# A change to a kernel

A Trainium2 kernel in raw Bass. Each change is traced through the code before it is run; then its result is given, and at the end why.

## The inputs

The reference program's inputs, by name, type and shape:

~~~text
x: float32 [32, 512, 56, 56]
L0_conv_fc_w: float32 [32, 512]
L0_conv_abn_g: float32 [32]
L0_conv_abn_b: float32 [32]
L0_conv_abn_m: float32 [32]
L0_conv_abn_v: float32 [32]
L0_conv_ch_w: float32 [512, 32]
L0_conv_ch_b: float32 [512]
L0_conv_fl_w: float32 [512, 32]
L0_conv_fl_b: float32 [512]
L0_conv_kn_w: float32 [4, 32]
L0_conv_kn_b: float32 [4]
L0_conv_weight: float32 [4, 512, 512]
L0_conv_bn_g: float32 [512]
L0_conv_bn_b: float32 [512]
L0_conv_bn_m: float32 [512]
L0_conv_bn_v: float32 [512]
~~~

## The kernel

This version passes the check below.

~~~python
import concourse.bass as bass
from concourse import mybir
from contextlib import ExitStack
P = 128
GROUP = 16
HIDDEN = 32
KERNELS = 4
CHUNKS = 7
RING = 2 * CHUNKS
BANKS = 7
X_SCALE = 256.0
W_TOP = 2.0 ** 15
GN_EPS = 1e-5
BN_EPS = 1e-5
def columns(ct):
    sizes = [("fc", ct * HIDDEN), ("heads", (2 * ct + KERNELS) * (HIDDEN + 1)),
             ("bn_v", ct), ("abn_v", HIDDEN), ("abn_g", HIDDEN), ("abn_b", HIDDEN), ("abn_m", HIDDEN),
             ("bn_g", ct), ("bn_b", ct), ("bn_m", ct), ("ident", P)]
    at, where = 0, {}
    for name, n in sizes:
        where[name] = (at, at + n)
        at += n
    return where, at
class Turn:
    def __init__(self, engine, i):
        self.engine, self.i, self.known = engine, i, {}
    def at(self, per_turn, c):
        if isinstance(self.i, int):
            return self.i * per_turn + c
        if per_turn not in self.known:
            self.known[per_turn] = self.engine.snap(self.i * per_turn)
        return self.known[per_turn] + c
def build(nc, x, wt, par, out):
    f32, f16 = mybir.dt.float32, mybir.dt.float16
    ALU, ACT, AX = mybir.AluOpType, mybir.ActivationFunctionType, mybir.AxisListType
    B, C, HW = x.shape
    CT = C // P
    COLS = HW // CHUNKS
    TURNS = B // 2
    HEADS = 2 * CT + KERNELS
    where, n_par = columns(CT)
    x_d = x.rearrange("b (t p) n -> b p t n", p=P)
    out_d = out.rearrange("b (t p) n -> b p t n", p=P)
    ctx = ExitStack()
    with ctx:
        def sb(name, shape, dt=f32):
            return ctx.enter_context(nc.sbuf_tensor(name, shape, dt))
        def sem(name):
            return ctx.enter_context(nc.semaphore(name))
        xs = sb("x_ring", [P, 2, CT, HW])
        xn = sb("x_norm", [P, 2, CT, COLS])
        xhi = sb("x_hi", [P, 2, CT, COLS], f16)
        xlo = sb("x_lo", [P, 2, CT, COLS], f16)
        y = sb("y", [P, 2, CT, COLS])
        w = sb("weight", [P, CT, KERNELS, CT, P])
        mix = sb("mixed_weight", [P, CT, CT, P])
        whi = sb("w_hi", [P, 2, CT, CT, P], f16)
        wlo = sb("w_lo", [P, 2, CT, CT, P], f16)
        pa = sb("params", [P, n_par])
        ones = sb("ones", [P, P])
        bst = sb("chunk_stats", [P, 2, CT, CHUNKS, 6])
        SQ = 32
        mv = sb("mean_var", [P, SQ // 2, 2])
        turned = sb("turned_mean_var", [P, SQ])
        group_sum = sb("group_sums", [P, 2, SQ // GROUP])
        back = sb("group_mean_rows", [P, 2, SQ // GROUP, GROUP])
        away = sb("turned_deviation", [P, SQ])
        spread = sb("turned_spread", [P, SQ])
        grouped = sb("group_mean_var", [P, 2, SQ // 2, 2])
        gm = sb("group_mean", [P, CT])
        dev = sb("mean_deviation", [P, CT])
        ve = sb("var_eps", [P, CT])
        ln = sb("ln_var", [P, CT])
        r0 = sb("rstd_guess", [P, CT])
        tmp = sb("newton", [P, CT])
        rstd = sb("rstd", [P, CT])
        nscale = sb("norm_scale", [P, 2, CT])
        nbias = sb("norm_bias", [P, 2, CT])
        pooled = sb("pooled", [P, CT])
        fcp = sb("fc_pooled", [P, CT, HIDDEN])
        fcs = sb("fc_sums", [P, HIDDEN])
        hid = sb("hidden", [P, HIDDEN + 1])
        prod = sb("head_products", [P, HEADS, HIDDEN + 1])
        fca = sb("fc_scaled", [P, CT, HIDDEN])
        hbias = sb("hidden_bias", [P, HIDDEN])
        z = sb("logits", [P, HEADS])
        kmax = sb("kernel_max", [P, 1])
        ez = sb("exp_logits", [P, HEADS])
        sig = sb("sigmoids", [P, 2 * CT])
        ksum = sb("kernel_sum", [P, 1])
        katt = sb("kernel_att", [P, KERNELS])
        catt = sb("channel_att_scaled", [P, CT])
        oscale = sb("out_scale", [P, 2, CT])
        V36 = CT + HIDDEN
        v_all = sb("bn_vars", [P, V36])
        ln_all = sb("bn_ln", [P, V36])
        r_all = sb("bn_guess", [P, V36])
        t_all = sb("bn_newton", [P, V36])
        rs_all = sb("bn_rstd", [P, V36])
        inv = sb("bn_scale", [P, CT])
        arow = sb("abn_scale", [P, HIDDEN])
        obias = sb("out_bias", [P, CT])
        wsum = sb("weight_abs_sums", [P, CT])
        wsum1 = sb("weight_abs_sum", [P, 1])
        wtop = sb("weight_top", [1, 1])
        wall = sb("weight_top_all", [P, 1])
        wscale = sb("weight_scale", [P, 1])
        acc = [ctx.enter_context(nc.psum_tensor(f"product_{k}", [P, 512], f32)) for k in range(BANKS)]
        small = ctx.enter_context(nc.psum_tensor("small", [P, 512], f32))
        hid_p = small[:, 256:256 + HIDDEN]
        top_row, top_all = small[0:1, 64:64 + P], small[:, 200:201]
        BLOCK_W = KERNELS * CT * P
        xn_free = xn[:, :, :, :].rearrange("p a t n -> p (a t n)")[:, 0:BLOCK_W]
        xhi0 = whi[:, 1].rearrange("p o t c -> p (o t c)")[:, 0:CT * COLS].rearrange("p (t n) -> p t n", t=CT)
        xlo0 = wlo[:, 1].rearrange("p o t c -> p (o t c)")[:, 0:CT * COLS].rearrange("p (t n) -> p t n", t=CT)
        xn0 = y[:, 1]
        awake = ones[:, :].bitcast(f16)
        def by_block(tile):
            return tile[:, :, :, :].rearrange("p o t c -> p o (t c)")
        def p_(name):
            return pa[:, where[name][0]:where[name][1]]
        def ring(slot):
            u, n = divmod(slot, CHUNKS)
            return xs[:, u, :, n * COLS:(n + 1) * COLS]
        params_in = sem("params_in")
        weight_in = [sem(f"weight_in_{o}") for o in range(CT)]
        piece_in = [sem(f"piece_in_{j}") for j in range(4 * CT)]
        tile_stats = sem("tile_stats")
        chunk_in = [sem(f"chunk_in_{k}") for k in range(RING)]
        chunk_out = [sem(f"chunk_out_{k}") for k in range(RING)]
        order = sem("vector_order")
        stats_done = sem("stats_done")
        wsum_ready = sem("wsum_ready")
        catt_ready = sem("catt_ready")
        oscale_ready = sem("oscale_ready")
        first_w_ready = sem("first_w_ready")
        wtop_ready = sem("wtop_ready")
        const_ready = sem("const_ready")
        means_ready = sem("means_ready")
        mv_clear = sem("mv_clear")
        var_ready = sem("var_ready")
        norm_ready = sem("norm_ready")
        pooled_ready = sem("pooled_ready")
        logits_ready = sem("logits_ready")
        att_ready = sem("att_ready")
        mix_ready = sem("mix_ready")
        first_mix_ready = sem("first_mix_ready")
        wlo_ready = sem("wlo_ready")
        lo_ready = sem("lo_ready")
        add_done = sem("add_done")
        ln_ready = sem("ln_ready")
        guess_ready = sem("guess_ready")
        exp_ready = sem("exp_ready")
        mix0_ready = sem("mix0_ready")
        whi_ready = sem("whi_ready")
        abs_done = sem("abs_done")
        first_whi_ready = sem("first_whi_ready")
        xn_ready = sem("xn_ready")
        hi_ready = sem("hi_ready")
        evac_done = sem("evac_done")
        bn_order = sem("bn_order")
        bn_vars_ready = sem("bn_vars_ready")
        bn_guess_ready = sem("bn_guess_ready")
        bn_ready = sem("bn_ready")
        fca_ready = sem("fca_ready")
        xn0_ready = sem("xn0_ready")
        first_hi_ready = sem("first_hi_ready")
        first_mix0_ready = sem("first_mix0_ready")
        residual_in = sem("residual_in")
        tail_biased = sem("tail_biased")
        tail_done = [sem(f"tail_done_{t}") for t in range(CT)]
        tail_out = [sem(f"tail_out_{t}") for t in range(CT)]
        mm_done = sem("mm_done")
        top_moved = sem("top_moved")
        hid_done = sem("hid_done")
        block = ctx.enter_context(nc.Block())
        NORM_AHEAD, SPLIT_AHEAD = 2, 1
        EARLY_ADDS = CHUNKS
        PIECES = [(0, 0, 1), (0, 1, 3), (0, 3, 5), (0, 5, 7), (1, 0, 2), (1, 2, 4), (1, 4, 6), (1, 6, 7),
                  (2, 0, 1), (2, 1, 3), (2, 3, 5), (2, 5, 7), (3, 0, 2), (3, 2, 4), (3, 4, 6), (3, 6, 7)]
        @block.sync
        def _(sp):
            def load(b, slot):
                n = slot % CHUNKS
                sp.dma_start(ring(slot), x_d[b, :, :, n * COLS:(n + 1) * COLS]).then_inc(chunk_in[slot], 16)
            for j, (t, n, end) in enumerate(PIECES):
                cols = slice(n * COLS, end * COLS)
                sp.dma_start(xs[:, 0, t, cols], x_d[0, :, t, cols]).then_inc(piece_in[j], 16)
            sp.dma_start(pa[:, :], par).then_inc(params_in, 16)
            for o in range(CT):
                sp.dma_start(w[:, o], wt[:, o]).then_inc(weight_in[o], 16)
            for slot in range(CHUNKS, RING):
                load(1, slot)
            def refill(s):
                if s < 2:
                    sp.wait_ge(first_hi_ready, CT * (s + 1))
                if s == 0:
                    sp.wait_ge(xn0_ready, CT)
                else:
                    sp.wait_ge(xn_ready, s + 1)
                load(2, s)
            def product_alone(s):
                sp.wait_ge(evac_done, BANKS + CT * (s + 1))
                sp.dma_start(out_d[0, :, :, s * COLS:(s + 1) * COLS], y[:, s % 2]).then_inc(chunk_out[s], 16)
            def first_half():
                refill(0)
                refill(1)
                refill(2)
                product_alone(0)
                product_alone(1)
                for s in range(3, CHUNKS):
                    refill(s)
                    product_alone(s - 1)
                product_alone(CHUNKS - 1)
            def body(i, last, first=False):
                turn = Turn(sp, i)
                if first:
                    first_half()
                for s in range(EARLY_ADDS if first else 0, RING - 1 if last else RING):
                    n = s % CHUNKS
                    b = 2 * i + s // CHUNKS
                    sp.wait_ge(add_done, turn.at(2 * RING, 4 + 2 * (s + 1)))
                    sp.dma_start(out_d[b, :, :, n * COLS:(n + 1) * COLS], ring(s)).then_inc(chunk_out[s], 16)
                    if not last:
                        sp.wait_ge(chunk_out[s], turn.at(16, 16))
                        load(b + 2, s)
            body(0, False, True)
            with sp.Fori(1, TURNS - 1) as i:
                body(i, False)
            body(TURNS - 1, True)
            for t in range(CT):
                sp.wait_ge(tail_done[t], 1)
                sp.dma_start(out_d[B - 1, :, t, (CHUNKS - 1) * COLS:], ring(RING - 1)[:, t]).then_inc(tail_out[t], 16)
            for s in range(RING):
                sp.wait_ge(chunk_out[s], 16 * (TURNS if s < RING - 1 else TURNS - 1))
            for t in range(CT):
                sp.wait_ge(tail_out[t], 16)
        @block.scalar
        def _(act):
            def norm(turn, f, t, fresh=False):
                u = f // CHUNKS % 2
                if t == 0:
                    act.wait_ge(norm_ready, turn.at(2, f // CHUNKS + 1))
                    if not fresh:
                        act.wait_ge(lo_ready, turn.at(RING, f - 1))
                ins = nc.scalar.activation(xn[:, f % 2, t], ring(f % RING)[:, t], ACT.Identity,
                                           bias=nbias[:, u, t:t + 1], scale=nscale[:, u, t:t + 1])
                if t == CT - 1:
                    ins.then_inc(xn_ready, 1)
            def split(turn, f):
                act.wait_ge(xn_ready, turn.at(RING, f + 1))
                nc.scalar.activation(xhi[:, f % 2], xn[:, f % 2], ACT.Copy).then_inc(hi_ready, 1)
            def evacuate(turn, s, t, first):
                k = 4 * s + t
                u = s // CHUNKS
                act.wait_ge(mm_done, turn.at(4 * RING, k + 1))
                if first and s < 2 + EARLY_ADDS:
                    if s >= 2 and t == 0:
                        act.wait_ge(chunk_out[s - 2], 16)
                elif t % 2 == 0:
                    act.wait_ge(add_done, turn.at(2 * RING, 2 * s + t // 2 + 1))
                nc.scalar.activation(y[:, s % 2, t], acc[k % BANKS][:, 0:COLS], ACT.Identity,
                                     bias=obias[:, t:t + 1], scale=oscale[:, u, t:t + 1]).then_inc(evac_done, 1)
            def guess(turn, b):
                act.wait_ge(var_ready, turn.at(2, b + 1))
                nc.scalar.activation(ln[:, :], ve[:, :], ACT.Ln).then_inc(ln_ready, 1)
                act.wait_ge(ln_ready, turn.at(2, b + 2))
                nc.scalar.activation(r0[:, :], ln[:, :], ACT.Exp, scale=-0.5).then_inc(guess_ready, 1)
            def exponentials(turn, b):
                act.wait_ge(logits_ready, turn.at(2, b + 1))
                nc.scalar.activation(ez[:, :], z[:, :], ACT.Exp, scale=-1.0).then_inc(exp_ready, 1)
            def first_mix(turn, b):
                act.wait_ge(att_ready, turn.at(2, b + 1))
                if b or not isinstance(turn.i, int):
                    act.wait_ge(wlo_ready, turn.at(2, b))
                nc.scalar.activation(by_block(mix), w[:, :, 0].rearrange("p o t c -> p o (t c)"), ACT.Copy,
                                     scale=katt[:, 0:1]).then_inc(mix0_ready, 1)
            def split_weight(turn, b):
                act.wait_ge(mix_ready, turn.at(2, b))
                for t in range(CT):
                    nc.scalar.activation(whi[:, b % 2, :, t], mix[:, :, t], ACT.Copy,
                                         scale=catt[:, t:t + 1]).then_inc(whi_ready, 1)
            def top(o):
                act.wait_ge(weight_in[o], 16)
                if o:
                    act.wait_ge(abs_done, o)
                nc.scalar.activation(xn_free, w[:, o].rearrange("p k t c -> p (k t c)"), ACT.Abs,
                                     accum_out=wsum[:, o:o + 1]).then_inc(abs_done, 1)
            def first_hi(s, t):
                if s == 0 and t == 0:
                    act.wait_ge(norm_ready, 1)
                nc.scalar.activation(xhi0[:, t] if s == 0 else xhi[:, 1, t], ring(s)[:, t], ACT.Identity,
                                     bias=nbias[:, 0, t:t + 1], scale=nscale[:, 0, t:t + 1]).then_inc(first_hi_ready, 1)
            def mix_first(o):
                if o == 1:
                    act.wait_ge(att_ready, 1)
                nc.scalar.activation(mix[:, o], w[:, o, 0], ACT.Copy,
                                     scale=katt[:, 0:1]).then_inc(first_mix0_ready, 1)
            def weight_hi(o):
                if o == 0:
                    act.wait_ge(catt_ready, 1)
                act.wait_ge(first_mix_ready, o + 1)
                for t in range(CT):
                    nc.scalar.activation(whi[:, 0, o, t], mix[:, o, t], ACT.Copy,
                                         scale=catt[:, t:t + 1]).then_inc(first_whi_ready, 1)
            act.preload_act_table_set("natural_log_exp_and_others")
            act.sem_inc(evac_done, BANKS)
            act.sem_inc(ln_ready, 1)
            act.sem_inc(guess_ready, 1)
            act.sem_inc(whi_ready, CT)
            act.sem_inc(mix0_ready, 1)
            act.sem_inc(xn_ready, 1)
            act.sem_inc(hi_ready, 2)
            start = Turn(act, 0)
            act.wait_ge(bn_vars_ready, 1)
            nc.scalar.activation(ln_all[:, :], v_all[:, :], ACT.Ln).then_inc(bn_guess_ready, 1)
            act.wait_ge(bn_guess_ready, 1)
            nc.scalar.activation(r_all[:, :], ln_all[:, :], ACT.Exp, scale=-0.5).then_inc(bn_guess_ready, 1)
            guess(start, 0)
            top(0)
            top(1)
            exponentials(start, 0)
            top(2)
            mix_first(1)
            first_hi(0, 0)
            top(3)
            mix_first(2)
            first_hi(0, 1)
            first_hi(0, 2)
            first_hi(0, 3)
            weight_hi(0)
            weight_hi(1)
            for t in range(CT):
                first_hi(1, t)
            mix_first(3)
            weight_hi(2)
            weight_hi(3)
            act.wait_ge(abs_done, CT)
            for t in range(CT):
                norm(start, 1, t, True)
            for t in range(CT):
                norm(start, 2, t, True)
            split(start, 2)
            act.wait_ge(oscale_ready, 1)
            def body(i, last, first=False):
                turn = Turn(act, i)
                early = {"guess": (3, 3), "exp": (4, 2), "mix": (4, 2), "split": (5, 3)}
                usual = {"guess": (3, 0), "exp": (4, 0), "mix": (4, 1), "split": (5, 2)}
                for s in range(RING):
                    n, b = s % CHUNKS, s // CHUNKS + 1
                    prepare = not (last and b == 2)
                    at = early if first and b == 1 else usual
                    for t in range(CT):
                        if t == 0 and not (first and s < 2) and not (last and s + SPLIT_AHEAD >= RING):
                            split(turn, s + SPLIT_AHEAD)
                        if not (last and s == RING - 1):
                            evacuate(turn, s, t, first)
                        if last and s == RING - 2:
                            nc.scalar.activation(ring(s + 1)[:, t], ring(s + 1)[:, t], ACT.Identity,
                                                 bias=obias[:, t:t + 1]).then_inc(tail_biased, 1)
                        if not (first and s == 0) and not (last and s + NORM_AHEAD >= RING):
                            norm(turn, s + NORM_AHEAD, t)
                        if prepare:
                            if (n, t) == at["guess"]:
                                guess(turn, b)
                            if (n, t) == at["exp"]:
                                exponentials(turn, b)
                            if (n, t) == at["mix"]:
                                first_mix(turn, b)
                            if (n, t) == at["split"]:
                                split_weight(turn, b)
            body(0, False, True)
            with act.Fori(1, TURNS - 1) as i:
                body(i, False)
            body(TURNS - 1, True)
        @block.vector
        def _(dve):
            done = [0]
            def step(ins):
                done[0] += 1
                ins.then_inc(order, 1)
            def after(turn, younger=0):
                dve.wait_ge(order, turn.at(2 * STEPS, done[0] - younger))
            STEPS = 28 + CT
            def stats(turn, f, t):
                if t == 0:
                    loads_before = f // RING + (1 if f % RING >= CHUNKS else 0)
                    dve.wait_ge(chunk_in[f % RING], turn.at(16, 16 * loads_before))
                ins = nc.vector.bn_stats(bst[:, f // CHUNKS % 2, t, f % CHUNKS], ring(f % RING)[:, t])
                if t == CT - 1:
                    ins.then_inc(stats_done, 1)
            def piece_stats(j):
                t, n, end = PIECES[j]
                dve.wait_ge(piece_in[j], 16)
                for n in range(n, end):
                    ins = nc.vector.bn_stats(bst[:, 0, t, n], ring(n)[:, t])
                    if t == CT - 1:
                        ins.then_inc(stats_done, 1)
                    elif n == CHUNKS - 1:
                        ins.then_inc(tile_stats, 1)
                if end < CHUNKS:
                    return
                if t == CT - 1:
                    stats_complete(start, 0)
                else:
                    dve.wait_ge(tile_stats, t + 1)
                    if t == 0:
                        dve.wait_ge(mv_clear, 2)
                ins = nc.vector.bn_aggr(mv[:, t], bst[:, 0, t].rearrange("p c k -> p (c k)"))
                if t == CT - 1:
                    ins.then_inc(means_ready, 1)
            def split(turn, f):
                dve.wait_ge(hi_ready, turn.at(RING, f + 1))
                nc.vector.tensor_tensor(xlo[:, f % 2], xn[:, f % 2], xhi[:, f % 2], ALU.subtract).then_inc(lo_ready, 1)
            def add(turn, s, half):
                dve.wait_ge(evac_done, turn.at(4 * RING, BANKS + 4 * s + 2 * half + 2))
                two = slice(2 * half, 2 * half + 2)
                nc.vector.tensor_tensor(ring(s)[:, two], ring(s)[:, two], y[:, s % 2, two], ALU.add).then_inc(add_done, 1)
            def newton(turn, r, guess_, v, t):
                step(nc.vector.tensor_tensor(t, guess_, guess_, ALU.mult))
                after(turn)
                step(nc.vector.tensor_tensor(t, t, v, ALU.mult))
                after(turn)
                step(nc.vector.tensor_scalar(t, t, -0.5, 1.5, ALU.mult, ALU.add))
                after(turn)
                step(nc.vector.tensor_tensor(r, guess_, t, ALU.mult))
                after(turn)
            def stats_complete(turn, b):
                dve.wait_ge(stats_done, turn.at(RING, CHUNKS * (b + 1)))
            def channel_means(turn, b):
                for t in range(CT):
                    ins = nc.vector.bn_aggr(mv[:, t], bst[:, b % 2, t].rearrange("p c k -> p (c k)"))
                ins.then_inc(means_ready, 1)
            def halves(tile):
                return tile.rearrange("p (g c) -> p g c", c=GROUP)
            def group_mean(turn, b):
                dve.wait_ge(means_ready, turn.at(2, b + 1))
                step(nc.vector.transpose(turned[:, :], mv[:, :, :].rearrange("p t k -> p (t k)")))
                after(turn)
                step(nc.vector.reduce_sum(group_sum[:, 0], halves(turned[:, :]), AX.X))
                after(turn)
                step(nc.vector.tensor_scalar(back[:, 0], group_sum[:, 0].unsqueeze(2).to_broadcast([P, SQ // GROUP, GROUP]),
                                             1.0 / GROUP, None, ALU.mult))
                after(turn)
            def group_var(turn, b):
                step(nc.vector.tensor_tensor(away[:, :], turned[:, :], back[:, 0].rearrange("p g c -> p (g c)"), ALU.subtract))
                after(turn)
                step(nc.vector.tensor_tensor(spread[:, :], away[:, :], away[:, :], ALU.mult))
                after(turn)
                step(nc.vector.reduce_sum(group_sum[:, 1], halves(spread[:, :]), AX.X))
                after(turn)
                step(nc.vector.tensor_scalar(back[:, 1], group_sum[:, 1].unsqueeze(2).to_broadcast([P, SQ // GROUP, GROUP]),
                                             1.0 / GROUP, None, ALU.mult))
                after(turn)
                step(nc.vector.transpose(grouped[:, :, :, :].rearrange("p j t k -> p (j t k)"),
                                         back[:, :, :, :].rearrange("p j g c -> p (j g c)")))
                after(turn)
                nc.vector.scalar_tensor_tensor(out=ve[:, :], in0=grouped[:, 0, 0:CT, 1], scalar=GN_EPS,
                                               in1=grouped[:, 1, 0:CT, 0], op0=ALU.add,
                                               op1=ALU.add).then_inc(var_ready, 1)
                step(nc.vector.tensor_tensor(dev[:, :], mv[:, 0:CT, 0], grouped[:, 0, 0:CT, 0], ALU.subtract))
                step(nc.vector.tensor_copy(gm[:, :], grouped[:, 0, 0:CT, 0]))
            def norms(turn, b):
                u = b % 2
                dve.wait_ge(guess_ready, turn.at(2, b + 2))
                newton(turn, rstd[:, :], r0[:, :], ve[:, :], tmp[:, :])
                step(nc.vector.tensor_tensor(pooled[:, :], dev[:, :], rstd[:, :], ALU.mult))
                step(nc.vector.tensor_scalar(nscale[:, u], rstd[:, :], X_SCALE, None, ALU.mult))
                after(turn, 1)
                step(nc.vector.tensor_tensor(fcp[:, :, :], fca[:, :, :],
                                             pooled[:, :].unsqueeze(2).to_broadcast([P, CT, HIDDEN]), ALU.mult))
                after(turn)
                nc.vector.tensor_reduce(fcs[:, :], fcp[:, :, :].rearrange("p t a -> p a t"), AX.X,
                                        ALU.add).then_inc(pooled_ready, 1)
                nc.vector.scalar_tensor_tensor(out=nbias[:, u], in0=gm[:, :], scalar=-1.0, in1=nscale[:, u],
                                               op0=ALU.mult, op1=ALU.mult).then_inc(norm_ready, 1)
            def logits(turn, b):
                dve.wait_ge(hid_done, turn.at(2, b + 1))
                step(nc.vector.tensor_tensor(hid[:, 0:HIDDEN], hid_p, hbias[:, :], ALU.add))
                after(turn)
                step(nc.vector.scalar_tensor_tensor(out=prod[:, :, :],
                                                    in0=hid[:, :].unsqueeze(1).to_broadcast([P, HEADS, HIDDEN + 1]),
                                                    scalar=0.0, in1=p_("heads").rearrange("p (j a) -> p j a", a=HIDDEN + 1),
                                                    op0=ALU.max, op1=ALU.mult))
                after(turn)
                step(nc.vector.tensor_reduce(z[:, :], prod[:, :, :], AX.X, ALU.add))
                after(turn)
                step(nc.vector.reduce_max(kmax[:, :], z[:, 2 * CT:HEADS], AX.X))
                after(turn)
                nc.vector.tensor_scalar(z[:, 2 * CT:HEADS], z[:, 2 * CT:HEADS], kmax[:, 0:1], -1.0,
                                        ALU.subtract, ALU.mult).then_inc(logits_ready, 1)
            def attentions(turn, b):
                dve.wait_ge(exp_ready, turn.at(2, b + 1))
                step(nc.vector.reduce_sum(ksum[:, :], ez[:, 2 * CT:HEADS], AX.X))
                step(nc.vector.tensor_scalar(sig[:, :], ez[:, 0:2 * CT], 1.0, None, ALU.add))
                after(turn, 1)
                step(nc.vector.reciprocal(ksum[:, :], ksum[:, :]))
                after(turn, 1)
                step(nc.vector.reciprocal(sig[:, :], sig[:, :]))
                after(turn, 1)
                nc.vector.tensor_scalar(katt[:, :], ez[:, 2 * CT:HEADS], ksum[:, 0:1], None,
                                        ALU.mult).then_inc(att_ready, 1)
            def scaled_attentions(turn, b):
                after(turn)
                step(nc.vector.tensor_tensor(oscale[:, b % 2], sig[:, CT:2 * CT], inv[:, :], ALU.mult))
                return nc.vector.tensor_scalar(catt[:, :], sig[:, 0:CT], wscale[:, 0:1], None, ALU.mult)
            def mix_kernel(turn, b, k):
                if k == 1:
                    dve.wait_ge(att_ready, turn.at(2, b + 1))
                    dve.wait_ge(mix0_ready, turn.at(2, b + 1))
                else:
                    after(turn)
                ins = nc.vector.scalar_tensor_tensor(out=by_block(mix), in0=w[:, :, k].rearrange("p o t c -> p o (t c)"),
                                                     scalar=katt[:, k:k + 1], in1=by_block(mix),
                                                     op0=ALU.mult, op1=ALU.add)
                if k == KERNELS - 1:
                    ins.then_inc(mix_ready, 1)
                else:
                    step(ins)
            def split_weight(turn, b, t):
                if t == 0:
                    dve.wait_ge(mix_ready, turn.at(2, b))
                dve.wait_ge(whi_ready, turn.at(2 * CT, CT * b + t + 1))
                ins = nc.vector.scalar_tensor_tensor(out=wlo[:, b % 2, :, t], in0=mix[:, :, t], scalar=catt[:, t:t + 1],
                                                     in1=whi[:, b % 2, :, t], op0=ALU.mult, op1=ALU.subtract)
                if t == CT - 1:
                    ins.then_inc(wlo_ready, 1)
                else:
                    step(ins)
            start = Turn(dve, 0)
            dve.sem_inc(add_done, 4 + 2 * EARLY_ADDS)
            nc.vector.memset(mv[:, :, :], 0.0).then_inc(mv_clear, 1)
            nc.vector.memset(hid[:, HIDDEN:HIDDEN + 1], 1.0).then_inc(mv_clear, 1)
            nc.vector.memset(ones[:, :], 1.0).then_inc(const_ready, 1)
            for j in range(len(PIECES)):
                piece_stats(j)
            group_mean(start, 0)
            group_var(start, 0)
            dve.wait_ge(fca_ready, 1)
            norms(start, 0)
            def add_kernel(o, k):
                if k == 1 and o:
                    dve.wait_ge(first_mix0_ready, o)
                else:
                    after(start)
                if k == 1:
                    dve.wait_ge(weight_in[o], 16)
                ins = nc.vector.scalar_tensor_tensor(out=mix[:, o], in0=w[:, o, k], scalar=katt[:, k:k + 1],
                                                     in1=mix[:, o], op0=ALU.mult, op1=ALU.add)
                if k == KERNELS - 1:
                    ins.then_inc(first_mix_ready, 1)
                else:
                    step(ins)
            def first_split(o):
                dve.wait_ge(first_mix_ready, o + 1)
                for t in range(CT):
                    dve.wait_ge(first_whi_ready, CT * o + t + 1)
                    nc.vector.scalar_tensor_tensor(out=wlo[:, 0, o, t], in0=mix[:, o, t], scalar=catt[:, t:t + 1],
                                                   in1=whi[:, 0, o, t],
                                                   op0=ALU.mult, op1=ALU.subtract).then_inc(first_w_ready, 1)
            def first_norm(t):
                if t == 0:
                    dve.wait_ge(norm_ready, 1)
                nc.vector.tensor_scalar(xn0[:, t], ring(0)[:, t], nscale[:, 0, t:t + 1], nbias[:, 0, t:t + 1],
                                        ALU.mult, ALU.add).then_inc(xn0_ready, 1)
            dve.wait_ge(bn_ready, 1)
            first_norm(0)
            logits(start, 0)
            attentions(start, 0)
            dve.wait_ge(att_ready, 1)
            dve.wait_ge(weight_in[0], 16)
            step(nc.vector.tensor_scalar(mix[:, 0], w[:, 0, 0], katt[:, 0:1], None, ALU.mult))
            add_kernel(0, 1)
            add_kernel(0, 2)
            add_kernel(0, 3)
            add_kernel(1, 1)
            add_kernel(1, 2)
            dve.wait_ge(abs_done, CT)
            nc.vector.reduce_sum(wsum1[:, :], wsum[:, :], AX.X).then_inc(wsum_ready, 1)
            add_kernel(1, 3)
            dve.wait_ge(top_moved, 1)
            nc.vector.reduce_max(wtop[:, :], top_row, AX.X).then_inc(wtop_ready, 1)
            first_norm(1)
            dve.wait_ge(top_moved, 2)
            step(nc.vector.tensor_scalar(wall[:, :], top_all, 1e-30, None, ALU.max))
            after(start)
            step(nc.vector.reciprocal(wscale[:, :], wall[:, :]))
            after(start)
            nc.vector.tensor_scalar(catt[:, :], sig[:, 0:CT], wscale[:, 0:1], W_TOP, ALU.mult,
                                    ALU.mult).then_inc(catt_ready, 1)
            step(nc.vector.tensor_scalar(wscale[:, :], wscale[:, :], W_TOP, None, ALU.mult))
            add_kernel(2, 1)
            dve.wait_ge(catt_ready, 1)
            first_split(0)
            add_kernel(2, 2)
            first_split(1)
            add_kernel(2, 3)
            add_kernel(3, 1)
            add_kernel(3, 2)
            add_kernel(3, 3)
            first_norm(2)
            first_norm(3)
            first_split(2)
            dve.wait_ge(xn0_ready, CT)
            dve.wait_ge(first_hi_ready, CT)
            nc.vector.tensor_tensor(xlo0, xn0, xhi0, ALU.subtract).then_inc(lo_ready, 1)
            first_split(3)
            step(nc.vector.tensor_scalar(inv[:, :], inv[:, :], wall[:, 0:1], 1.0 / (W_TOP * X_SCALE), ALU.mult, ALU.mult))
            after(start)
            nc.vector.tensor_tensor(oscale[:, 0], sig[:, CT:2 * CT], inv[:, :], ALU.mult).then_inc(oscale_ready, 1)
            dve.wait_ge(first_hi_ready, 2 * CT)
            dve.wait_ge(xn_ready, 2)
            nc.vector.tensor_tensor(xlo[:, 1], xn[:, 1], xhi[:, 1], ALU.subtract).then_inc(lo_ready, 1)
            dve.sem_inc(wlo_ready, 1)
            split(start, 2)
            before = done[0]
            def stats_at(s, t):
                u, n = divmod(s, CHUNKS)
                near, far = CHUNKS * (u + 1), CHUNKS * (u + 2)
                whole = {(0, 0): near + 3, (0, 2): near + 4, (1, 0): near + 5, (1, 3): near + 6,
                         (2, 2): far, (4, 0): far + 1, (6, 2): far + 2}
                return [(whole[n, t], tile) for tile in range(CT)] if (n, t) in whole else []
            def first_stats_at(s, t):
                whole = {(0, 0): 7, (0, 1): 8, (0, 2): 9, (0, 3): 10, (2, 2): 11, (2, 3): 12, (3, 0): 13,
                         (3, 2): 14, (5, 0): 15, (6, 2): 16}
                return [(whole[s, t], tile) for tile in range(CT)] if (s, t) in whole else []
            def body(i, last, first=False):
                turn = Turn(dve, i)
                done[0] = before
                early = {"means": (3, 1), "mean": (3, 1), "var": (3, 1), "norms": (4, 0), "logits": (4, 2),
                         "att": (4, 3), "mix": [(5, 0), (5, 1), (5, 2)], "split": {(6, 0): (0, 1, 2, 3)}}
                usual = {"means": (2, 0), "mean": (2, 1), "var": (3, 0), "norms": (3, 1), "logits": (3, 3),
                         "att": (4, 1), "mix": [(4, 2), (5, 0), (5, 1)], "split": {(5, 3): (0, 1), (6, 0): (2, 3)}}
                for s in range(RING):
                    n, b = s % CHUNKS, s // CHUNKS + 1
                    prepare = not (last and b == 2)
                    at = early if first and b == 1 else usual
                    for t in range(CT):
                        if (n, t) == (2, 0) and prepare and at is usual:
                            stats_complete(turn, b)
                        if t == 0 and s and not (first and s - 1 < EARLY_ADDS):
                            add(turn, s - 1, 1)
                        for f, tile in (first_stats_at if first and s < CHUNKS else stats_at)(s, t):
                            if not (last and f >= RING):
                                stats(turn, f, tile)
                        if prepare and (n, t) == at["norms"]:
                            norms(turn, b)
                        if prepare and (n, t) == at["att"]:
                            attentions(turn, b)
                            step(scaled_attentions(turn, b))
                        if t == 1 and not (first and s < 2) and not (last and s + SPLIT_AHEAD >= RING):
                            split(turn, s + SPLIT_AHEAD)
                        if t == 2 and not (first and s < EARLY_ADDS) and not (last and s == RING - 1):
                            add(turn, s, 0)
                        if prepare:
                            if (n, t) == at["means"]:
                                if at is early:
                                    stats_complete(turn, b)
                                channel_means(turn, b)
                            if (n, t) == at["mean"]:
                                group_mean(turn, b)
                            if (n, t) == at["var"]:
                                group_var(turn, b)
                            if (n, t) == at["logits"]:
                                logits(turn, b)
                            if (n, t) in at["mix"]:
                                mix_kernel(turn, b, 1 + at["mix"].index((n, t)))
                            if (n, t) in at["split"]:
                                for j in at["split"][n, t]:
                                    split_weight(turn, b, j)
                    if s == CHUNKS - 1:
                        assert done[0] - before == STEPS, done[0] - before
                if not last:
                    add(turn, RING - 1, 1)
                    return
                for t in range(CT):
                    k = CT * (RING - 1) + t
                    dve.wait_ge(tail_biased, t + 1)
                    dve.wait_ge(mm_done, turn.at(4 * RING, k + 1))
                    nc.vector.scalar_tensor_tensor(out=ring(RING - 1)[:, t], in0=acc[k % BANKS][:, 0:COLS],
                                                   scalar=oscale[:, 1, t:t + 1], in1=ring(RING - 1)[:, t],
                                                   op0=ALU.mult, op1=ALU.add).then_inc(tail_done[t], 1)
            body(0, False, True)
            with nc.Fori(1, TURNS - 1, engines=[mybir.EngineType.DVE], head_slot={mybir.EngineType.DVE: 0}) as i:
                body(i, False)
            body(TURNS - 1, True)
        @block.gpsimd
        def _(pool):
            done = [0]
            def step(ins):
                done[0] += 1
                ins.then_inc(bn_order, 1)
            def after():
                pool.wait_ge(bn_order, done[0])
            pool.wait_ge(params_in, 16)
            nc.gpsimd.tensor_scalar(v_all[:, :], pa[:, where["bn_v"][0]:where["abn_v"][1]], BN_EPS, None,
                                    ALU.add).then_inc(bn_vars_ready, 1)
            pool.wait_ge(bn_guess_ready, 2)
            step(nc.gpsimd.tensor_tensor(t_all[:, :], r_all[:, :], r_all[:, :], ALU.mult))
            after()
            step(nc.gpsimd.tensor_tensor(t_all[:, :], t_all[:, :], v_all[:, :], ALU.mult))
            after()
            step(nc.gpsimd.tensor_scalar(t_all[:, :], t_all[:, :], -0.5, 1.5, ALU.mult, ALU.add))
            after()
            step(nc.gpsimd.tensor_tensor(rs_all[:, :], r_all[:, :], t_all[:, :], ALU.mult))
            after()
            step(nc.gpsimd.tensor_tensor(arow[:, :], p_("abn_g"), rs_all[:, CT:V36], ALU.mult))
            step(nc.gpsimd.tensor_tensor(inv[:, :], p_("bn_g"), rs_all[:, 0:CT], ALU.mult))
            after()
            nc.gpsimd.tensor_tensor(fca[:, :, :], p_("fc").rearrange("p (t a) -> p t a", t=CT),
                                    arow[:, :].unsqueeze(1).to_broadcast([P, CT, HIDDEN]), ALU.mult).then_inc(fca_ready, 1)
            step(nc.gpsimd.tensor_tensor(hbias[:, :], p_("abn_m"), arow[:, :], ALU.mult))
            step(nc.gpsimd.tensor_tensor(obias[:, :], p_("bn_m"), inv[:, :], ALU.mult))
            after()
            step(nc.gpsimd.tensor_tensor(hbias[:, :], p_("abn_b"), hbias[:, :], ALU.subtract))
            after()
            nc.gpsimd.tensor_tensor(obias[:, :], p_("bn_b"), obias[:, :], ALU.subtract).then_inc(bn_ready, 1)
            def residual(s):
                cols = slice(s * COLS, (s + 1) * COLS)
                pool.wait_ge(chunk_out[s], 16)
                pool.dma_start(out_d[0, :, :, cols], x_d[0, :, :, cols], accum_op=ALU.add).then_inc(residual_in, 16)
            for s in range(EARLY_ADDS):
                residual(s)
            pool.wait_ge(residual_in, 16 * EARLY_ADDS)
        @block.tensor
        def _(pe):
            def hidden(turn, b):
                pe.wait_ge(pooled_ready, turn.at(2, b + 1))
                nc.tensor.matmul(hid_p, ones[:, :], fcs[:, :], start=True, stop=True).then_inc(hid_done, 1)
            start = Turn(pe, 0)
            pe.wait_ge(params_in, 16)
            pe.wait_ge(const_ready, 1)
            hidden(start, 0)
            def keep_awake(n):
                for _ in range(n):
                    nc.tensor.matmul(acc[BANKS - 1][:, 0:2 * P], awake[:, 0:P], awake[:, :], start=True, stop=True)
            keep_awake(40)
            pe.wait_ge(wsum_ready, 1)
            nc.tensor.matmul(top_row, wsum1[:, 0:1], p_("ident"), start=True, stop=True).then_inc(top_moved, 1)
            keep_awake(5)
            pe.wait_ge(wtop_ready, 1)
            nc.tensor.matmul(top_all, ones[0:1, :], wtop[0:1, 0:1], start=True, stop=True).then_inc(top_moved, 1)
            keep_awake(9)
            def product(turn, s, o):
                k = 4 * s + o
                u = s // CHUNKS
                if o == 0:
                    if s % CHUNKS == 0:
                        pe.wait_ge(wlo_ready, turn.at(2, u + 1))
                    pe.wait_ge(lo_ready, turn.at(RING, s + 1))
                pe.wait_ge(evac_done, turn.at(4 * RING, k + 1))
                bank = acc[k % BANKS][:, 0:COLS]
                for t in range(CT):
                    hi, lo = xhi[:, s % 2, t], xlo[:, s % 2, t]
                    nc.tensor.matmul(bank, whi[:, u, o, t], hi, start=(t == 0), stop=False)
                    nc.tensor.matmul(bank, whi[:, u, o, t], lo, start=False, stop=False)
                    ins = nc.tensor.matmul(bank, wlo[:, u, o, t], hi, start=False, stop=(t == CT - 1))
                ins.then_inc(mm_done, 1)
            def first_bank(s, o):
                return acc[(CT * s + o) % BANKS][:, 0:COLS]
            def first_high(s, o, t):
                if t == 0:
                    pe.wait_ge(evac_done, CT * s + o + 1)
                hi = xhi0[:, t] if s == 0 else xhi[:, 1, t]
                pe.wait_ge(first_hi_ready, CT * s + t + 1)
                pe.wait_ge(first_whi_ready, CT * o + t + 1)
                nc.tensor.matmul(first_bank(s, o), whi[:, 0, o, t], hi, start=(t == 0), stop=False)
            def first_weight_low(s, o, t):
                hi = xhi0[:, t] if s == 0 else xhi[:, 1, t]
                pe.wait_ge(first_w_ready, CT * o + t + 1)
                nc.tensor.matmul(first_bank(s, o), wlo[:, 0, o, t], hi, start=False, stop=False)
            def first_low(s, o):
                lo = xlo0 if s == 0 else xlo[:, 1]
                pe.wait_ge(lo_ready, s + 1)
                for t in range(CT):
                    ins = nc.tensor.matmul(first_bank(s, o), whi[:, 0, o, t], lo[:, t], start=False, stop=(t == CT - 1))
                ins.then_inc(mm_done, 1)
            def first_products():
                for o in (0, 1):
                    for t in range(CT):
                        first_high(0, o, t)
                    for t in range(CT):
                        first_weight_low(0, o, t)
                for t in range(CT):
                    for o in (0, 1):
                        first_high(1, o, t)
                        first_weight_low(1, o, t)
                for s in (0, 1):
                    for t in range(CT):
                        first_high(s, 2, t)
                for s in (0, 1):
                    for t in range(CT):
                        first_weight_low(s, 2, t)
                for t in range(CT):
                    first_high(0, 3, t)
                first_low(0, 0)
                for t in range(CT):
                    first_weight_low(0, 3, t)
                for o in range(1, CT):
                    first_low(0, o)
                for o in range(CT - 1):
                    first_low(1, o)
                for t in range(CT):
                    first_high(1, CT - 1, t)
                    first_weight_low(1, CT - 1, t)
                first_low(1, CT - 1)
            def body(i, last, first=False):
                turn = Turn(pe, i)
                if first:
                    first_products()
                for s in range(2 if first else 0, RING):
                    n, b = s % CHUNKS, s // CHUNKS + 1
                    prepare = not (last and b == 2)
                    for o in range(CT):
                        product(turn, s, o)
                        if prepare and (n, o) == ((4, 1) if first and b == 1 else (3, 2)):
                            hidden(turn, b)
            body(0, False, True)
            with pe.Fori(1, TURNS - 1) as i:
                body(i, False)
            body(TURNS - 1, True)
def kernel(x, L0_conv_fc_w, L0_conv_abn_g, L0_conv_abn_b, L0_conv_abn_m, L0_conv_abn_v, L0_conv_ch_w, L0_conv_ch_b,
           L0_conv_fl_w, L0_conv_fl_b, L0_conv_kn_w, L0_conv_kn_b, L0_conv_weight, L0_conv_bn_g, L0_conv_bn_b,
           L0_conv_bn_m, L0_conv_bn_v):
    import numpy as np
    import concourse.bacc as bacc
    from concourse.bass_utils import run_bass_kernel_spmd
    x = np.asarray(x)
    B, C, H, W = x.shape
    CT = C // P
    where, n_par = columns(CT)
    f = np.float32
    par = np.zeros((P, n_par), f)
    def put(name, a):
        a = np.asarray(a)
        lo, hi = where[name]
        par[:, lo:hi] = a.reshape(-1, hi - lo)
    def by_channel(a):
        a = np.asarray(a)
        return np.swapaxes(a.reshape(CT, P, *a.shape[1:]), 0, 1)
    def everywhere(a):
        a = np.asarray(a)
        return np.broadcast_to(a, (P, *a.shape))
    put("fc", by_channel(np.asarray(L0_conv_fc_w).T))
    heads = np.concatenate([by_channel(L0_conv_ch_w), by_channel(L0_conv_fl_w), everywhere(L0_conv_kn_w)], 1)
    biases = np.concatenate([by_channel(L0_conv_ch_b), by_channel(L0_conv_fl_b), everywhere(L0_conv_kn_b)], 1)
    put("heads", np.concatenate([heads, biases[:, :, None]], 2))
    for name, a in (("g", L0_conv_abn_g), ("b", L0_conv_abn_b), ("m", L0_conv_abn_m), ("v", L0_conv_abn_v)):
        put("abn_" + name, everywhere(a))
    for name, a in (("g", L0_conv_bn_g), ("b", L0_conv_bn_b), ("m", L0_conv_bn_m), ("v", L0_conv_bn_v)):
        put("bn_" + name, by_channel(a))
    put("ident", np.eye(P, dtype=f))
    wt = np.asarray(L0_conv_weight).reshape(KERNELS, CT, P, CT, P)
    wt = np.ascontiguousarray(wt.transpose(4, 1, 0, 3, 2))
    nc = bacc.Bacc("TRN2", target_bir_lowering=False, num_devices=1)
    arrays = {"x": np.ascontiguousarray(x.reshape(B, C, H * W)), "wt": wt, "par": par}
    args = [nc.dram_tensor(n, a.shape, mybir.dt.from_np(a.dtype), kind="ExternalInput").ap() for n, a in arrays.items()]
    out = nc.dram_tensor("out", (B, C, H * W), mybir.dt.float32, kind="ExternalOutput").ap()
    build(nc, *args, out)
    r = run_bass_kernel_spmd(nc, [arrays], core_ids=[0])
    return r.results[0]["out"].reshape(B, C, H, W)
~~~

## The check

Each version is built for the chip and then run in the instruction-level simulator with its race detector on. The run must end, and the outputs must be finite and agree with the reference within bounds. A version can fail by a data race, a semaphore race, a deadlock, NaN or inf, wrong values, a read of memory that it has not written, or a refusal by the build. The simulator fills memory that was never written with NaN and refuses most reads of bytes that still belong to an earlier tile. The race detector takes semaphore waits and drains, with what follows from them, as order. Queue order serves between TensorE's matmuls and transposes, except in the row-tile case below; on another engine it does not order a compute instruction's write after an earlier compute instruction's read, whatever the distance. It also counts as data races, when nothing orders them, two engines on one PSUM bank and 32-partition quadrant, reads included; two matmuls from different row tiles of one tiling mode into one bank and quadrant; and two Pool instructions in which different Q7 cores both read or both write the same 16 partitions, the cores being counted from each operand's start partition. A wait on an engine's compute instruction covers its earlier compute instructions. Most reads of SBUF or PSUM bytes last written under another tensor's name are refused, padding included.

## Change 1, to the kernel above

~~~diff
--- before.py
+++ after.py
@@ -335,9 +335,6 @@
             mix_first(3)
             weight_hi(2)
             weight_hi(3)
-            act.wait_ge(abs_done, CT)
-            for t in range(CT):
-                norm(start, 1, t, True)
             for t in range(CT):
                 norm(start, 2, t, True)
             split(start, 2)
@@ -715,6 +712,13 @@
             step(nc.gpsimd.tensor_tensor(hbias[:, :], p_("abn_b"), hbias[:, :], ALU.subtract))
             after()
             nc.gpsimd.tensor_tensor(obias[:, :], p_("bn_b"), obias[:, :], ALU.subtract).then_inc(bn_ready, 1)
+            pool.wait_ge(norm_ready, 1)
+            pool.wait_ge(abs_done, CT)
+            pool.wait_ge(catt_ready, 1)
+            for t in range(CT):
+                ins = nc.gpsimd.tensor_scalar(xn[:, 1, t], ring(1)[:, t], nscale[:, 0, t:t + 1], nbias[:, 0, t:t + 1],
+                                              ALU.mult, ALU.add)
+            ins.then_inc(xn_ready, 1)
             def residual(s):
                 cols = slice(s * COLS, (s + 1) * COLS)
                 pool.wait_ge(chunk_out[s], 16)
~~~

### Trace

1. Hunk 1 removes from the scalar queue `act.wait_ge(abs_done, CT)` and the four `norm(start, 1, t, True)`, which wrote `xn[:, 1, t]` from `ring(1)` and raised `xn_ready` once at t=3. Hunk 2 adds to the Pool queue, after `bn_ready`, waits on `norm_ready` 1, `abs_done` 4 and `catt_ready` 1, four `tensor_scalar` writes of `xn[:, 1, t]`, and one increment of `xn_ready` on the last.

2. Operands. `xn`, `ring(1)`, `nscale` and `nbias` are all fp32 SBUF, so Pool may use them. `scale * x + bias` becomes `mult` then `add`, the same formula. Each Q7 core handles its own 16 partitions of every operand from partition 0, so no two cores meet. No tensor is added.

3. Are the Pool inputs ready? `norm_ready` 1 follows DVE's `nbias` write. `nscale[:, 0]` was written earlier by a step, and the following `after(turn)` covers it. `ring(1)` came by the pieces, each waited on through `piece_in[j]` before the statistics. These reads are ordered.

4. Does the removed `abs_done` wait leave `norm(start, 2)` unordered? It writes `xn[:, 0]`, while `top(3)` wrote `xn_free`, the first 2048 columns. On the scalar queue, `weight_hi(0)` waits for `catt_ready` 1. DVE raises that after its own `dve.wait_ge(abs_done, CT)` and the `top_moved` chain. So `norm(start, 2)` is behind all four `top` writes; that overwrite is closed by `catt_ready`. If COLS is 448, columns 1792 to 2047 lie in `xn[:, 1]`, and Pool waits for `abs_done` 4 itself.

5. Could it deadlock? Pool needs `catt_ready`, which depends on `bn_ready` (raised just before), abs sums and PE, none of them on `xn[:, 1]`. The residual DMAs come later and nothing before them waits for them. No cycle.

6. Count of `xn_ready`. Before: `act.sem_inc(xn_ready, 1)` gives 1, norm 1 gives 2, norm 2 gives 3, all on one engine in that order. Now: 1 from the scalar queue, plus 1 from Pool, plus 1 from scalar norm 2. The initial increment precedes Pool's, since `norm_ready` needs `guess_ready` from scalar work after it. The total after the prologue is still 3, so later targets such as `turn.at(RING, f + 1)` with f=3 (4) count right.

7. Are Pool's increment and norm 2's increment ordered? Norm 2 is `fresh`, so it waits only for `norm_ready` 1. Before it scalar waits for `catt_ready`, `first_mix_ready` up to 4 and `att_ready`; all come from DVE. Pool waits for `catt_ready` and then runs freely. No line makes scalar wait for Pool's four instructions before norm 2, nor Pool for norm 2. The two increments are unordered.

8. Which waits see this? `split(start, 2)` on scalar waits for 3, which needs both, so it is sound. DVE's `dve.wait_ge(xn_ready, 2)` before `xlo[:, 1] = xn[:, 1] - xhi[:, 1]` is met by 1 plus either increment. If norm 2 supplies it, DVE reads `xn[:, 1]` while Pool may still write. SP's `refill(1)` also waits for `xn_ready` 2 and then loads `ring(1)`, which Pool may still be reading. Neither consumer has another wait on Pool: DVE's `first_hi_ready` 8 is scalar work, as is SP's.

9. Does likely timing hide it? After `catt_ready` Pool has four tiles, while scalar has sixteen `weight_hi` activations, four `first_hi` and a mix to go, part of them behind DVE. Pool probably finishes first, giving right values in the simulated run. Order in time is not order by wait, and the level 2 can still be met by two different increments.

10. Later uses: norm 3 overwrites `xn[:, 1]` after `lo_ready` 2. That would follow Pool's write only if DVE's wait really covered Pool; the same ambiguity feeds it.

11. Weighing: values, operands, space and progress hold. The certain fault is `xn_ready` raised by Pool and scalar with nothing ordering the two, under waits for 2 on DVE and SP. The data races on `xn[:, 1]` and `ring(1)` are its consequences, possible only when the wrong increment meets the wait. The forecast is a semaphore race report, with a data race as the second candidate.

Verdict before the run: it fails with a semaphore race (chance of passing: 6 in 100).

### Result

The version failed with a semaphore race.

~~~text
SemaphoreRace: SP (I-85) waits for semaphore $177 xn_ready >= 2, which can be met by Pool (I-2753) (incremented it to 2) and also by Activation (I-476) (incremented it to 3): on hardware the wait may pass after either.
~~~

## Trying a fix

Steps 7 and 8 found this fault: SP (I-85) is `refill(1)` waiting for `xn_ready` 2, Pool (I-2753) the added increment, Activation (I-476) norm 2's. The repair tried orders norm 2's increment after Pool's; a scalar wait does so for DVE's wait too.

~~~diff
--- before.py
+++ after.py
@@ -336,4 +336,5 @@
             weight_hi(2)
             weight_hi(3)
+            act.wait_ge(xn_ready, 2)
             for t in range(CT):
                 norm(start, 2, t, True)
~~~

Before norm 2 the scalar queue has raised `xn_ready` only once, so level 2 needs Pool's increment, and norm 2's follows it. SP and DVE waiting for 2 are then behind Pool's last read and write. The total stays 3. Pool needs `norm_ready`, `abs_done` and `catt_ready`, none of which depends on norm 2, so no cycle forms. What remains is a fault that the first report hid, which looks unlikely. Chance of passing: 92 in 100.

The patched version passed the check.

The run confirms that one added scalar wait removes the report and that values and progress hold; the patched version was not run on a chip. It cures the fault and keeps the four `norm` writes on Pool. It gives up the overlap of Pool's four instructions with scalar norm 2; `split(start, 2)` waited for both anyway. DVE's `dve.wait_ge(xn_ready, 2)` is mended by the same line.

## Why change 1 failed

The rule comes from the message: where a wait can be met before every increment has come, the same increments must always be the ones that meet it. An increment that the wait did not count is safe if ordered after the wait or after the increments counted. Before change 1, `norm(start, 1, t, True)` and norm 2 stood on the scalar queue in that order, so level 2 always meant that `xn[:, 1]` was written.

A chip is exposed too. The Trainium skill's architecture page says the engines run in parallel and synchronise only through semaphores. If norm 2 finished first, SP could load over `ring(1)` while Pool reads it, and DVE could subtract from an unfinished `xn[:, 1]`. That order is not run.

The trace in hindsight. The forecast was right. Steps 7 and 8 decided it, and they hold. The message names the SP wait of step 8. The counts stand on recount: the prologue total is 3, and after `catt_ready` the scalar queue still has sixteen `weight_hi` activations, four `first_hi` and one mix before norm 2. Step 9's "Pool probably finishes first" was a guess about timing; the message agrees with it. Step 10 is false where it says that norm 3 would follow Pool's write of `xn[:, 1]` only if DVE's wait covered Pool. Already in change 1, `split(start, 2)` stands before norm 3 on the scalar queue and waits for `xn_ready` 3, which needs Pool's increment as well as norm 2's.

To carry over. When work moves to another engine but keeps raising the old counting semaphore, check every wait on that semaphore for whether the remaining engine's next increment could meet it instead. A kept total does not keep the meaning of each level.
